# Attention pipeline: output projection delayed by one more head, score lead cut from six to five, PSUM ring and semaphore offsets renumbered

A Trainium2 kernel in raw Bass, reviewed for correctness before it was run.

## The reference

~~~python
import numpy as np
import jax
import jax.numpy as jnp
def _softmax(x, axis=-1):
    return jax.nn.softmax(x, axis=axis)
def _gelu(x):
    return jax.nn.gelu(x, approximate=True)
def _silu(x):
    return jax.nn.silu(x)
def _sigmoid(x):
    return jax.nn.sigmoid(x)
def _layernorm(x, axis=-1, eps=1e-05):
    m = jnp.mean(x, axis=axis, keepdims=True)
    v = jnp.var(x, axis=axis, keepdims=True)
    return (x - m) / jnp.sqrt(v + eps)
def _scatter_add(tgt, idx, src, axis=0):
    return tgt.at[idx].add(src)
def _segment_sum(src, seg, n):
    return jax.ops.segment_sum(src, seg, n)
kernel_name = 'mk_macaron_d1_jaxref_r8_023bc1'
def setup_inputs(seed: int=0):
    np.random.seed(seed)
    _w = jnp.asarray
    def _L0_attn_setup():
        import jax, jax.numpy as jnp
        import numpy as np
        KEY_DIM = 16
        key = jax.random.key(seed)
        k1, k2, k3, k4, k5 = jax.random.split(key, 5)
        B, N, D, H, KD, VD = (2, 256, 128, 16, 16, 64)
        return {'x': jax.random.normal(k1, (B, N, D), dtype=jnp.float32), 'query_proj': jax.random.normal(k2, (H, KD, D), dtype=jnp.float32) * 0.02, 'key_proj': jax.random.normal(k3, (H, KD, D), dtype=jnp.float32) * 0.02, 'value_proj': jax.random.normal(k4, (H, VD, D), dtype=jnp.float32) * 0.02, 'output_proj': jax.random.normal(k5, (D, H, VD), dtype=jnp.float32) * 0.02}
    _L0_attn_in = _L0_attn_setup()
    def _L0_ffn_setup():
        import jax, jax.numpy as jnp
        import numpy as np
        NS, L, H = (8, 256, 128)
        M, E, K = (512, 8, 2)
        EPS = 1e-09
        key = jax.random.key(seed)
        ks = jax.random.split(key, 5)
        s = 0.02
        return {'x': jax.random.normal(ks[0], (NS, L, H), jnp.float32), 'Wr': jax.random.normal(ks[1], (H, E), jnp.float32) * s, 'br': jnp.zeros((E,), jnp.float32), 'W1': jax.random.normal(ks[2], (E, H, M), jnp.float32) * s, 'b1': jnp.zeros((E, M), jnp.float32), 'W2': jax.random.normal(ks[3], (E, M, H), jnp.float32) * s, 'b2': jnp.zeros((E, H), jnp.float32)}
    _L0_ffn_in = _L0_ffn_setup()
    _d = {'L0_attn_x': _L0_attn_in['x'], 'L0_attn_query_proj': _L0_attn_in['query_proj'], 'L0_attn_key_proj': _L0_attn_in['key_proj'], 'L0_attn_value_proj': _L0_attn_in['value_proj'], 'L0_attn_output_proj': _L0_attn_in['output_proj'], 'L0_ffn_Wr': _L0_ffn_in['Wr'], 'L0_ffn_br': _L0_ffn_in['br'], 'L0_ffn_W1': _L0_ffn_in['W1'], 'L0_ffn_b1': _L0_ffn_in['b1'], 'L0_ffn_W2': _L0_ffn_in['W2'], 'L0_ffn_b2': _L0_ffn_in['b2']}
    _x0 = _d['L0_attn_x']
    _d['L0_attn_x'] = jax.random.normal(jax.random.fold_in(jax.random.key(seed), 1), (2, 1024, 128), dtype=_x0.dtype)
    del _x0
    return _d
def reference(L0_attn_x, L0_attn_query_proj, L0_attn_key_proj, L0_attn_value_proj, L0_attn_output_proj, L0_ffn_Wr, L0_ffn_br, L0_ffn_W1, L0_ffn_b1, L0_ffn_W2, L0_ffn_b2):
    def _L0_attn_ref(x, query_proj, key_proj, value_proj, output_proj):
        import jax, jax.numpy as jnp
        import numpy as np
        KEY_DIM = 16
        q = jnp.einsum('bnd,hkd->bnhk', x, query_proj)
        k = jnp.einsum('bnd,hkd->bnhk', x, key_proj)
        v = jnp.einsum('bnd,hvd->bnhv', x, value_proj)
        sim = jnp.einsum('bnkh,bmhk->bnhm', q, k)
        scale = jnp.asarray(1.0 / np.sqrt(KEY_DIM), dtype=sim.dtype)
        attn = jax.nn.softmax(sim * scale, axis=1)
        o = jnp.einsum('bnhm,bmhv->bnhv', attn, v)
        return jnp.einsum('bnhv,dhv->bnd', o, output_proj)
    def _L0_ffn_ref(x, Wr, br, W1, b1, W2, b2):
        import jax, jax.numpy as jnp
        import numpy as np
        NS, L, H = (8, 256, 128)
        M, E, K = (512, 8, 2)
        EPS = 1e-09
        ns, seq, h = x.shape
        flat = x.reshape(-1, h)
        logits = flat @ Wr + br
        probs = jax.nn.softmax(logits, axis=-1)
        vals, idx = jax.lax.top_k(probs, K)
        w = vals / (jnp.sum(vals, axis=-1, keepdims=True) + EPS)
        out_acc = jnp.zeros_like(flat)
        weight_acc = jnp.zeros((flat.shape[0],), flat.dtype)
        for e in range(E):
            we = jnp.sum(w * (idx == e), axis=-1)
            hmid = jax.nn.gelu(flat @ W1[e] + b1[e], approximate=False)
            y = hmid @ W2[e] + b2[e]
            out_acc = out_acc + we[:, None] * y
            weight_acc = weight_acc + we
        out = out_acc / (weight_acc[:, None] + EPS)
        return out.reshape(ns, seq, h)
    x = L0_attn_x
    x = x + 0.5 * _L0_ffn_ref(_layernorm(x, axis=-1), L0_ffn_Wr, L0_ffn_br, L0_ffn_W1, L0_ffn_b1, L0_ffn_W2, L0_ffn_b2)
    x = x + _L0_attn_ref(_layernorm(x, axis=-1), L0_attn_query_proj, L0_attn_key_proj, L0_attn_value_proj, L0_attn_output_proj)
    x = x + 0.5 * _L0_ffn_ref(_layernorm(x, axis=-1), L0_ffn_Wr, L0_ffn_br, L0_ffn_W1, L0_ffn_b1, L0_ffn_W2, L0_ffn_b2)
    return x
_drawn_inputs = setup_inputs
def setup_inputs(seed=0):
    import zlib
    import numpy as np
    out = dict(_drawn_inputs(seed))
    spreads = {'L0_ffn_br': (0.0, 0.1), 'L0_ffn_b1': (0.0, 0.469), 'L0_ffn_b2': (0.0, 0.1)}
    factors = {'L0_attn_query_proj': 8.0,
     'L0_attn_key_proj': 8.0,
     'L0_attn_value_proj': 8.0,
     'L0_attn_output_proj': 8.0}
    for name, (base, spread) in spreads.items():
        noise = np.random.default_rng([zlib.crc32(name.encode()), seed]).standard_normal(out[name].shape)
        drawn = base * np.exp(spread * noise) if base else spread * noise
        out[name] = jnp.asarray(drawn.astype(out[name].dtype))
    for name, factor in factors.items():
        out[name] = (out[name] * factor).astype(out[name].dtype)
    return out
~~~

## The kernel before

This version passed the check below.

Parts that the change does not touch are left out, as marked.

~~~python
import concourse.bass as bass
from concourse import mybir
from contextlib import ExitStack
F32 = mybir.dt.float32
F32R = mybir.dt.float32r
ALU = mybir.AluOpType
ACT = mybir.ActivationFunctionType
AX = mybir.AxisListType
P = 128
D = 128
B, N = 2, 1024
TOK = B * N
NT = TOK // P
GR = TOK // 512
TPG = NT // GR
E, M = 8, 512
MC = M // P
H, KD, VD = 16, 16, 64
QUAD = 4
QUADS = H // QUAD
MT = N // P
LN_EPS = 1e-5
EPS = 1e-9
SCALE = float(KD) ** -0.5
PARTS = 4
C_ID, C_PRI = 0, P
C_W = P + E
def macaron_kernel(nc, x, cst, wqk, wv, wo, wr, br, w1, b1, w2, b2, out):
    ctx = ExitStack()
    with ctx:
        def sem(name):
            return ctx.enter_context(nc.semaphore(name))
        def sb(name, shape, dt, stack=ctx):
            return stack.enter_context(nc.sbuf_tensor(name, shape, dt))
        ps = ctx.enter_context(nc.psum_tensor("ps", [P, 8 * 512], F32))
        def bank(b, n=1):
            return ps[:, b * 512:(b + n) * 512]
        xt = sb("xt", [P, NT, D], F32)
        heads_out = ExitStack()
# ... lines 40 to 79 left out
        RING = 4
        att = ExitStack()
        V = sb("V", [P, NT, H * VD], F32, att)
# ... lines 83 to 87 left out
        aT = sb("aT", [P, TOK], F32, att)
        vs = sb("vs", [P, RING, 2 * VD], F32R, att)
        vsn = sb("vsn", [P, 2, VD], F32, att)
        efn = sb("efn", [P, 2, N], F32, att)
        ef = sb("ef", [P, RING, N], F32, att)
        vq = sb("vq", [P, 2, MT, 2 * VD], F32, att)
        ks = sb("ks", [P, 2, 2, N], F32R, att)
# ... lines 95 to 103 left out
        early.close()
        ehi = sb("ehi", [P, RING, N], F32R, att)
        elo = sb("elo", [P, RING, N], F32R, att)
        att.close()
        qkd = nc.dram_tensor("qk_parts", [2, H, 2, KD, TOK], F32, kind="Internal").ap()
        gd = [nc.dram_tensor(f"gates{f}", [P, P], F32, kind="Internal").ap() for f in range(2)]
# ... lines 110 to 115 left out
        class Norm:
            def __init__(self, k, src):
# ... lines 118 to 128 left out
                self.lo = sem(f"n{k}_lo")
        norms = [Norm(0, None), Norm(1, acc), Norm(2, aT), Norm(3, acc)]
        def back_bank(n, g):
            return g % 2 if n.k == 2 else (4, 5, 0, 1)[g]
        def back_pe(pe, n, g):
            if n.k == 2 and g >= 2:
                pe.wait_ge(n.res, g - 1)
            for t in range(TPG):
# ... lines 137 to 151 left out
        def norm_pe(pe, n, F):
            for g in range(GR + 1):
                if n.k == 2 and g < 2:
                    pe.wait_ge(s_sum, B * QUADS * OUTS + SUM0 - 1 + g)
                    back_pe(pe, n, g + 2)
                if g < GR:
# ... lines 158 to 169 left out
        def norm_pool(pool, n):
            for g in range(GR):
                r = rstd[:, g * TPG:(g + 1) * TPG]
                pool.wait_ge(n.mv, g + 1)
                nc.gpsimd.tensor_scalar(r, mv[:, g * TPG:(g + 1) * TPG, 1], LN_EPS, None, ALU.add).then_inc(n.eps, 1)
                pool.wait_ge(n.eps, g + 1)
                nc.gpsimd.tensor_tensor(r, r, mhalf[:, :], ALU.pow).then_inc(n.rstd, 1)
        def statistics_dve(dve, n, g):
            if n.src is None:
                dve.wait_ge(s_x[g], 16)
            else:
# ... lines 181 to 212 left out
        class Ffn:
            def __init__(self, f, n, after):
# ... lines 215 to 235 left out
                self.gb = [sem(f"f{f}_gb{u}") for u in range(2)]
                self.b1 = [sem(f"f{f}_b1{u}") for u in range(2)]
        ffns = [Ffn(0, norms[0], norms[1]), Ffn(1, norms[2], norms[3])]
        Y0 = A0 = 2
        S0 = L0 = 4
        SKEW = 3
# ... lines 242 to 247 left out
        def load_bias(q, F, e, u):
            q.dma_start(b1_sb[:, u, :], b1[bass.ds(e, 1), :, :].rearrange("a p n -> (a p) n")).then_inc(F.b1[u], 16)
        def first_weights_sync(sp, F):
            for e in range(2):
# ... lines 252 to 286 left out
        def next_expert(i, s):
            return s % GR == 0 and not (isinstance(i, int) and i == E // 2 - 1 and s >= GR)
        def logits_pe(pe, F, g):
            pe.wait_ge(F.n.x32, g + 1)
# ... lines 291 to 294 left out
        def ffn_pe(pe, F):
            pe.wait_ge(F.n.lo, GR)
            def hidden(i, s, mc):
                u, tt = (s // GR) % 2, s % GR
                if tt == 0 and mc == 0:
                    pe.wait_ge(F.wready, i * 2 + (s // GR + 1))
                if not (isinstance(i, int) and i == 0 and s == 0):
                    pe.wait_ge(F.gelu, i * 32 + (4 * s + mc - 3))
                w = slice(mc * P, (mc + 1) * P)
# ... lines 304 to 321 left out
            def body(i, first, last):
                for s in range(2 * GR):
                    if first and s == 2:
                        pe.wait_ge(F.g, 1)
                        nc.tensor.transpose(bank(7)[:, 0:P], gte[:, :, :].rearrange("p e t -> p (e t)"),
                                            ident).then_inc(F.gT, 1)
                    for mc in range(MC):
                        if not (last and s == 2 * GR - 1):
                            hidden(i, s + 1, mc)
                        if first and s == 3 and mc == 0:
                            pe.wait_ge(F.gTs, 1)
                        output(i, s, mc)
# ... lines 334 to 338 left out
        def ffn_act(act, F):
            act.wait_ge(F.sh, 1)
            nc.scalar.activation(pr[:, :, :], pr[:, :, :], ACT.Exp).then_inc(F.ex, 1)
            def front(i, s):
                u = s // GR % 2
                if s % GR == 0:
                    act.wait_ge(F.b1[u], i * 16 + (s // (2 * GR) + 1) * 16)
                for mc in range(MC):
                    act.wait_ge(F.h, i * 32 + (4 * s + mc + 1))
# ... lines 348 to 357 left out
            def body(i, first, last):
                for s in range(2 * GR):
                    if not (last and s == 2 * GR - 1):
                        front(i, s + 1)
                    back(i, s)
            front(0, 0)
            ffn_units(act, body)
        def ffn_pool(pool, F):
# ... lines 366 to 369 left out
            def body(i, first, last):
                for s in range(2 * GR):
# ... lines 372 to 374 left out
                    nc.gpsimd.tensor_tensor(a, a, ysc[:, s % 2, :], ALU.add).then_inc(F.acc, 1)
                    if tt == GR - 2 and not last:
                        pool.wait_ge(F.whi, i * 2 + (s // GR + 3))
                        low_weights(F, s // GR)
# ... lines 379 to 382 left out
        def ffn_dve(dve, F):
# ... lines 384 to 395 left out
            def router():
# ... lines 397 to 402 left out
                def over(t):
                    return t.unsqueeze(2).broadcast_to([P, NT, E])
                dve.wait_ge(F.ex, 1)
                link(nc.vector.tensor_reduce(col[:, :], pr[:, :, :], AX.X, ALU.add))
# ... lines 407 to 441 left out
                for last in range(2):
# ... lines 443 to 446 left out
                    linked()
                    link(nc.vector.tensor_scalar(col[:, :], col[:, :], EPS, None, ALU.add))
                    yield
                    linked()
# ... lines 451 to 457 left out
            def front(i, s, gates=iter(())):
                dve.wait_ge(F.y, i * 8 + (s + Y0 - 1))
                for mc in range(MC):
                    dve.wait_ge(F.gelu, i * 32 + (4 * s + mc + 1))
                    nc.vector.tensor_copy(hhi[:, s % 2, mc, :], hf[:, mc, :]).then_inc(F.hi, 1)
                    next(gates, None)
                    dve.wait_ge(F.hi, i * 32 + (4 * s + mc + 1))
                    nc.vector.tensor_tensor(hlo[:, s % 2, mc, :], hf[:, mc, :], hhi[:, s % 2, mc, :].bitcast(F32),
                                            ALU.subtract).then_inc(F.lo, 1)
                    next(gates, None)
            def back(i, s):
                u, tt = s // GR, s % GR
# ... lines 470 to 473 left out
                nc.vector.scalar_tensor_tensor(ysc[:, s % 2, :], bank(4 + s % 4), b2_sb[:, bass.ds(i * 2 + u, 1)],
                                               gb[:, u, tt * 512:(tt + 1) * 512], ALU.add,
                                               ALU.mult).then_inc(F.scaled, 1)
            def body(i, first, last):
                for s in range(2 * GR):
                    if not (last and s + SKEW >= 2 * GR):
                        front(i, s + SKEW)
                    back(i, s)
            gates = router()
            for _ in range(3):
                next(gates)
            for s in range(SKEW):
                front(0, s, gates)
            for _ in gates:
                pass
            dve.wait_ge(F.gT, 1)
            nc.vector.tensor_copy(gT[:, :], bank(7)[:, 0:P]).then_inc(F.gTs, 1)
            ffn_units(dve, body)
        s_wv = sem("s_wv")
        s_wqk = sem("s_wqk")
        s_whi = sem("s_whi")
        s_wlo = sem("s_wlo")
        s_qk = sem("s_qk")
        s_qkhi = sem("s_qkhi")
        s_qklo = sem("s_qklo")
        s_st = [sem(f"s_st{u}") for u in range(4)]
        s_v = sem("s_v")
        s_va = sem("s_va")
        s_vq = [sem(f"s_vq{u}") for u in range(2)]
        s_k0 = sem("s_k0")
        s_a0 = sem("s_a0")
        s_pair = [sem(f"s_pair{u}") for u in range(2)]
        s_wo = [sem(f"s_wo{u}") for u in range(2)]
        s_s = sem("s_s")
        s_max = sem("s_max")
        s_exp = sem("s_exp")
        s_hi = sem("s_hi")
        s_lo = sem("s_lo")
        s_rs = sem("s_rs")
        s_vsh = sem("s_vsh")
        s_vsl = sem("s_vsl")
        s_vsn = sem("s_vsn")
        s_av = sem("s_av")
        s_avh = sem("s_avh")
        s_o = sem("s_o")
        s_op = sem("s_op")
        s_sum = sem("s_sum")
        EXP0, LO0, AV0, O0, OP0, SUM0 = 3, RING, 8, 2, 4, 3
        STEPS = 4 * MT
        PST = 2 * MT
        CYCLE = 4
        WHOLE = [1]
        SPLIT = [r for r in range(CYCLE) if r not in WHOLE]
        def step(i, b, s):
            return i * STEPS + (b * QUADS * STEPS + s)
        def kind(s):
            return WHOLE if s % CYCLE in WHOLE else SPLIT
        def is_whole(s):
            return kind(s) is WHOLE
        def nth(i, b, s):
            n, per_quad = len(kind(s)), STEPS // CYCLE * len(kind(s))
            return i * per_quad + (b * QUADS * per_quad + s // CYCLE * n + kind(s).index(s % CYCLE))
        def slot_of(s):
            return nth(0, 0, s) % (2 if is_whole(s) else RING)
        def wait_slot(eng, i, b, s):
            used = s - 1
            while kind(used) is not kind(s) or slot_of(used) != slot_of(s):
                used -= 1
            eng.wait_ge(s_av, step(i, b, used + (AV0 + 1)))
        LEAD = 6
        OUTS = STEPS // MT
        def ring_slot(s):
            r = s % STEPS
            return (r + sum(x < r for x in range(LEAD % MT, STEPS, MT))) % 3
        OUT_SLOT = (LEAD % MT + 1) % 3
        def out_bank(i, b, s):
            very_last = isinstance(i, int) and b == B - 1 and s == STEPS + MT - 1
            return 2 * (ring_slot(STEPS - 1) if very_last else OUT_SLOT)
        def out_number(i, b, s):
            return i * OUTS + (b * QUADS * OUTS + (s + 1) // MT - 2)
        ROTATED = range(MT, STEPS + MT)
        def quads(eng, b, body):
            with eng.Fori(0, QUADS - 1) as i:
                body(i, b)
            body(QUADS - 1, b)
        def placed(i, b, s):
            if s >= STEPS and isinstance(i, int) and i == QUADS - 1:
                i, b, s = 0, b + 1, s - STEPS
            return (i, b, s) if b < B else None
        def head(i, b, h):
            return i * 4 + (b * H + h)
        UNITS = [(what, hg, g) for g in range(GR) for what in range(2) for hg in range(2)]
        def att_sync(sp):
            def load_pair(b, j, u):
                cols = slice(b * N, (b + 1) * N)
                for hh in range(2):
                    for part in range(2):
                        rows = slice(hh * 64 + 2 * part * KD, hh * 64 + 2 * (part + 1) * KD)
                        src = qkd[0, bass.ds(j * 2 + hh, 1), part, :, cols].broadcast_to([2, KD, N])
                        sp.dma_start(qs[rows, u, :].bitcast(F32), src).then_inc(s_pair[u], 16)
                    rows = slice(hh * 64, hh * 64 + PARTS * KD)
                    src = qkd[1, bass.ds(j * 2 + hh, 1), :, :, cols].rearrange("a c k n -> (a c k) n")
                    src = src.unsqueeze(0).broadcast_to([2, 2 * KD, N])
                    sp.dma_start(ks[rows, u, hh, :].bitcast(F32), src).then_inc(s_pair[u], 16)
            def load_wo(j, u):
                for part in range(2):
                    sp.dma_start(wo_sb[part * VD:(part + 1) * VD, 2 * u:2 * u + 2, :],
                                 wo[bass.ds(j * 2, 2), :, :].rearrange("a v d -> v a d")).then_inc(s_wo[u], 16)
            def load_values(b, j, u):
                src = V[:, b * MT:(b + 1) * MT, bass.ds(j * (2 * VD), 2 * VD)]
                sp.dma_start(vq[:, u, :, :], src).then_inc(s_vq[u], 16)
            def stage(n):
                what, hg, g = UNITS[n]
                sp.wait_ge(s_qklo, n + 1)
                rows = slice(hg * 8, hg * 8 + 8)
                for part, st in enumerate((sthi, stlo)):
                    dst = qkd[what, rows, part, :, g * 512:(g + 1) * 512]
                    sp.dma_start(dst, st[:, n % 4, :].bitcast(F32)).then_inc(s_st[n % 4], 16)
            early_units = len(UNITS) * 3 // 4
            for n in range(early_units):
                stage(n)
            for u in range(4):
                sp.wait_ge(s_st[u], 32 * len(UNITS) // B // 4)
            sp.wait_ge(s_k0, 1)
            load_pair(0, 0, 0)
            for n in range(early_units, len(UNITS)):
                stage(n)
            load_pair(0, 1, 1)
            sp.wait_ge(s_va, NT)
            for p in range(2):
                load_values(0, p, p)
            for p in range(2):
                load_wo(p, p)
            for u in range(4):
                sp.wait_ge(s_st[u], 32 * len(UNITS) // 4)
            def body(i, b):
                wrapped = isinstance(i, int)
                if wrapped and b == B - 1:
                    return
                for u in range(2):
                    sp.wait_ge(s_s, step(i, b, (u + 1) * PST))
                    if wrapped:
                        load_pair(b + 1, u, u)
                    else:
                        load_pair(b, i * 2 + (u + 2), u)
                    sp.wait_ge(s_av, step(i, b, (u + 1) * PST + AV0))
                    if wrapped:
                        load_values(b + 1, u, u)
                    else:
                        load_values(b, i * 2 + (u + 2), u)
                for u in range(2):
                    sp.wait_ge(s_op, out_number(i, b, (2 * u + 3) * MT - 1) + (1 + OP0))
                    load_wo(u if wrapped else i * 2 + (u + 2), u)
            for b in range(B):
                quads(sp, b, body)
        def att_pe(pe):
            n = norms[1]
            for g in range(2):
                forward_pe(pe, n, g)
            pe.wait_ge(s_wlo, 2)
            def values(unit):
                t, half = divmod(unit, 2)
                if unit >= 2:
                    pe.wait_ge(s_va, unit - 1)
                w = slice(half * 512, (half + 1) * 512)
                cols = slice(t * P, (t + 1) * P)
                o = bank(4 + unit % 2)
                nc.tensor.matmul(o, xlo[:, cols], wvhi[:, w], start=True, stop=False)
                nc.tensor.matmul(o, xhi[:, cols], wvlo[:, w], start=False, stop=False)
                nc.tensor.matmul(o, xhi[:, cols], wvhi[:, w], start=False, stop=True).then_inc(s_v, 1)
            for u, (what, hg, g) in enumerate(UNITS):
                if what == 0 and hg == 0:
                    pe.wait_ge(n.lo, g + 1)
                if u >= 2:
                    pe.wait_ge(s_qklo, u - 1)
                cols = slice(g * 512, (g + 1) * 512)
                w = slice((what * 2 + hg) * P, (what * 2 + hg + 1) * P)
                o = bank(2 + u % 2)
                nc.tensor.matmul(o, wqklo[:, w], xhi[:, cols], start=True, stop=False)
                nc.tensor.matmul(o, wqkhi[:, w], xlo[:, cols], start=False, stop=False)
                nc.tensor.matmul(o, wqkhi[:, w], xhi[:, cols], start=False, stop=True).then_inc(s_qk, 1)
                values(u)
                if u % 4 == 1 and g < 2:
                    forward_pe(pe, n, g + 2)
            for unit in range(len(UNITS), 2 * NT):
                values(unit)
            pe.wait_ge(s_va, 2 * NT)
            pe.wait_ge(s_qklo, len(UNITS))
            def scores(i, b, s):
                if placed(i, b, s) is None:
                    return
                i, b, s = placed(i, b, s)
                p, r = divmod(s, PST)
                hh, m = divmod(r, MT)
                if r == 0:
                    pe.wait_ge(s_pair[p % 2], i * 96 + ((b * QUADS + p // 2) * 96 + 96))
                behind = (s - LEAD) % MT
                if behind == 3:
                    pe.wait_ge(s_sum, out_number(i, b, s - LEAD - 4) + (1 + SUM0))
                else:
                    back = 2 if behind in (1, 2) else 3
                    pe.wait_ge(s_exp, step(i, b, s + (EXP0 + 1 - back)))
                slot = ring_slot(s)
                for half in range(2):
                    last = nc.tensor.matmul(bank(2 * slot + half), ks[:, p % 2, hh, m * P:(m + 1) * P],
                                            qs[:, p % 2, half * 512:(half + 1) * 512], start=True, stop=True)
                last.then_inc(s_s, 1)
            def products(i, b, s):
                if placed(i, b, s) is None:
                    return
                i, b, s = placed(i, b, s)
                r = s % MT
                if is_whole(s):
                    pe.wait_ge(s_exp, step(i, b, s + (1 + EXP0)))
                    pe.wait_ge(s_vsn, nth(i, b, s) + 1)
                else:
                    pe.wait_ge(s_lo, nth(i, b, s) + (1 + LO0))
                    pe.wait_ge(s_vsl, nth(i, b, s) + 1)
                for half in range(2):
                    cols = slice(half * 512, (half + 1) * 512)
                    if r == 0:
                        pe.wait_ge(s_o, head(i, b, s // MT) * 2 + (half + 1))
                    if is_whole(s):
                        n = slot_of(s)
                        last = nc.tensor.matmul(bank(6 + half)[0:VD, :], vsn[:, n, :], efn[:, n, cols],
                                                start=False, stop=False)
                    else:
                        n = slot_of(s)
                        nc.tensor.matmul(bank(6 + half), vs[:, n, :], elo[:, n, cols], start=(r == 0), stop=False)
                        last = nc.tensor.matmul(bank(6 + half), vs[:, n, :], ehi[:, n, cols],
                                                start=False, stop=(r == MT - 1))
                    if half == 0 and r == MT - 1:
                        last.then_inc(s_avh, 1)
                last.then_inc(s_av, 1)
            def outproj(i, b, s):
                p, half = divmod((s + 1) // MT - 2, 2)
                n = out_number(i, b, s)
                used = s + LEAD - 1
                while placed(i, b, used) is None or 2 * ring_slot(used) != out_bank(i, b, s):
                    used -= 1
                pe.wait_ge(s_exp, step(i, b, used + (1 + EXP0)))
                pe.wait_ge(s_o, head(i, b, 2 * p + 1) * 2 + (half + 1 + O0))
                pe.wait_ge(s_wo[p], i * 32 + (b * QUADS + 1) * 32)
                for hh in range(2):
                    last = nc.tensor.matmul(bank(out_bank(i, b, s)), wo_sb[:, 2 * p + hh, :],
                                            oT[:, 2 * p + hh, half * 512:(half + 1) * 512],
                                            start=(hh == 0), stop=(hh == 1))
                last.then_inc(s_op, 1)
            def pe_step(i, b, s, out):
                if s % MT != 0:
                    scores(i, b, s + LEAD)
                products(i, b, s)
                if s % MT == MT - 1:
                    scores(i, b, s + LEAD + 1)
                if s % MT == 0 and out:
                    outproj(i, b, s - 1)
            for s in range(LEAD + 1):
                scores(0, 0, s)
            for s in range(MT + 1):
                pe_step(0, 0, s, False)
            def body(i, b):
                last = isinstance(i, int) and b == B - 1
                for s in ROTATED:
                    if last and s + 1 == STEPS - 2:
                        pe.wait_ge(s_exp, step(i, b, STEPS - 1 + EXP0))
                        for g in range(2):
                            back_pe(pe, norms[2], g)
                    pe_step(i, b, s + 1, True)
            for b in range(B):
                quads(pe, b, body)
        def att_weights_sync(sp):
            sp.dma_start(wqkraw[:, :], wqk).then_inc(s_wqk, 16)
            sp.dma_start(wvraw[:, :], wv).then_inc(s_wv, 16)
        def att_weights_act(act):
            act.wait_ge(s_wqk, 16)
            nc.scalar.activation(wqkhi[:, :], wqkraw[:, :], ACT.Copy).then_inc(s_whi, 1)
            act.wait_ge(s_wv, 16)
            nc.scalar.activation(wvhi[:, :], wvraw[:, :], ACT.Copy).then_inc(s_whi, 1)
        def att_weights_pool(pool):
            pool.wait_ge(s_whi, 1)
            nc.gpsimd.tensor_tensor(wqklo[:, :], wqkraw[:, :], wqkhi[:, :].bitcast(F32), ALU.subtract).then_inc(s_wlo, 1)
            pool.wait_ge(s_whi, 2)
            nc.gpsimd.tensor_tensor(wvlo[:, :], wvraw[:, :], wvhi[:, :].bitcast(F32), ALU.subtract).then_inc(s_wlo, 1)
        def att_act(act):
            for g in range(2):
                high_act(act, norms[1], g)
            def values(unit):
                t, half = divmod(unit, 2)
                act.wait_ge(s_v, unit + 1)
                nc.scalar.activation(V[:, t, half * 512:(half + 1) * 512], bank(4 + unit % 2),
                                     ACT.Copy).then_inc(s_va, 1)
            for n, (what, hg, g) in enumerate(UNITS):
                act.wait_ge(s_qk, n + 1)
                if n >= 4:
                    act.wait_ge(s_st[n % 4], 32 * (n // 4))
                nc.scalar.activation(sthi[:, n % 4, :], bank(2 + n % 2), ACT.Copy,
                                     scale=(SCALE, 1.0)[what]).then_inc(s_qkhi, 1)
                values(n)
                if n % 4 == 1 and g < 2:
                    high_act(act, norms[1], g + 2)
            for unit in range(len(UNITS), 2 * NT):
                values(unit)
            nc.scalar.activation(mark[:, 12:13], ident[:, 0:1], ACT.Copy).then_inc(s_exp, EXP0)
            def exps(i, b, s):
                at = placed(i, b, s)
                if at:
                    i1, b1, s1 = at
                    c = s1 % 8
                    act.wait_ge(s_max, step(i1, b1, s1 + 1))
                    if is_whole(s1):
                        wait_slot(act, i1, b1, s1)
                        e = efn[:, slot_of(s1), :]
                    else:
                        act.wait_ge(s_lo, nth(i1, b1, s1) + 1)
                        e = ef[:, slot_of(s1), :]
                    nc.scalar.activation(e, bank(2 * ring_slot(s1), 2), ACT.Exp, bias=nmax[:, c:c + 1],
                                         accum_out=esum[:, c:c + 1]).then_inc(s_exp, 1)
                if s > 0 and not is_whole(s - 1):
                    i1, b1, s1 = placed(i, b, s - 1)
                    act.wait_ge(s_exp, step(i1, b1, s1 + (1 + EXP0)))
                    wait_slot(act, i1, b1, s1)
                    n = slot_of(s1)
                    nc.scalar.activation(ehi[:, n, :], ef[:, n, :], ACT.Copy).then_inc(s_hi, 1)
# ... lines 797 to 799 left out
            def body(i, b):
                for s in range(STEPS):
                    exps(i, b, s + 1)
            for b in range(B):
                quads(act, b, body)
        def att_dve(dve):
# ... lines 806 to 815 left out
            for u, (what, hg, g) in enumerate(UNITS):
# ... lines 817 to 820 left out
                if u == 1:
                    scaled_dve(dve, n, 3)
                if u % 4 == 2 and g < 2:
                    low_dve(dve, n, g + 2)
            nc.vector.memset(mark[:, 8:9], 0.0).then_inc(s_av, AV0)
            nc.vector.memset(mark[:, 9:10], 0.0).then_inc(s_lo, LO0)
            nc.vector.memset(mark[:, 10:11], 0.0).then_inc(s_op, OP0)
            nc.vector.memset(mark[:, 11:12], 0.0).then_inc(s_o, O0)
            nc.vector.memset(mark[:, 13:14], 0.0).then_inc(s_sum, SUM0)
            def front(i, b, s):
                at = placed(i, b, s)
                if at:
                    i1, b1, s1 = at
                    dve.wait_ge(s_s, step(i1, b1, s1 + 1))
                    nc.vector.tensor_reduce(nmax[:, s1 % 8:s1 % 8 + 1], bank(2 * ring_slot(s1), 2), AX.X, ALU.max,
                                            negate=True).then_inc(s_max, 1)
                def values(i, b, s):
                    h = s // MT
                    return vq[:, h // 2 % 2, s % MT, h % 2 * VD:(h % 2 + 1) * VD]
                one = placed(i, b, s - 1) if s >= 1 else None
                two = placed(i, b, s - 2) if s >= 2 else None
                if one:
                    i1, b1, s1 = one
                    c = s1 % 8
                    dve.wait_ge(s_exp, step(i1, b1, s1 + (1 + EXP0)))
                    nc.vector.reciprocal(rsum[:, c:c + 1], esum[:, c:c + 1]).then_inc(s_rs, 1)
                if two and not is_whole(two[2]):
                    i2, b2, s2 = two
                    c, n = s2 % 8, slot_of(s2)
                    dve.wait_ge(s_vsh, nth(i2, b2, s2) + 1)
                    nc.vector.scalar_tensor_tensor(vs[:, n, VD:2 * VD], values(i2, b2, s2), rsum[:, c:c + 1],
                                                   vs[:, n, 0:VD].bitcast(F32), ALU.mult,
                                                   ALU.subtract).then_inc(s_vsl, 1)
                if one:
                    c = s1 % 8
                    wait_slot(dve, i1, b1, s1)
                    dve.wait_ge(s_rs, step(i1, b1, s1 + 1))
                    if s1 % PST == 0:
                        p1 = s1 // PST
                        dve.wait_ge(s_vq[p1 % 2], i1 * 16 + (b1 * QUADS + p1 // 2 + 1) * 16)
                    if is_whole(s1):
                        dst, done = vsn[:, slot_of(s1), :], s_vsn
                    else:
                        dst, done = vs[:, slot_of(s1), 0:VD], s_vsh
                    nc.vector.tensor_scalar(dst, values(i1, b1, s1), rsum[:, c:c + 1], None,
                                            ALU.mult).then_inc(done, 1)
            AHEAD = 5
            def dve_step(i, b, s, out):
                if s % MT > 2:
                    front(i, b, s + AHEAD)
                if s % MT == MT - 1:
                    at = placed(i, b, s)
                    if at:
                        i1, b1, s1 = at
                        h = s1 // MT
                        dve.wait_ge(s_op, out_number(i1, b1, (h // 2 * 2 + 3 - QUAD) * MT - 1) + (1 + OP0))
                        for half in range(2):
                            if half == 0:
                                dve.wait_ge(s_avh, head(i1, b1, h + 1))
                            else:
                                dve.wait_ge(s_av, step(i1, b1, s1 + (1 + AV0)))
                            nc.vector.tensor_copy(oT[:, h % QUAD, half * 512:(half + 1) * 512],
                                                  bank(6 + half)).then_inc(s_o, 1)
                    for k in range(3):
                        front(i, b, s + AHEAD + 1 + k)
                    if out:
                        n, half = out_number(i, b, s), (s + 1) // MT % 2
                        dve.wait_ge(s_op, n + (1 + OP0))
                        dve.wait_ge(s_sum, n + SUM0)
                        a = aT[:, b * N + half * 512:b * N + (half + 1) * 512]
                        nc.vector.tensor_tensor(a, a, bank(out_bank(i, b, s)), ALU.add).then_inc(s_sum, 1)
            for s in range(AHEAD + 3):
                front(0, 0, s)
            for s in range(MT):
                dve_step(0, 0, s, False)
            def body(i, b):
                last = isinstance(i, int) and b == B - 1
                for s in ROTATED:
                    if last and s == STEPS - 1:
                        for g in range(2):
                            statistics_dve(dve, norms[2], g)
                    if last and s == STEPS + MT - 1:
                        for g in range(2):
                            scaled_dve(dve, norms[2], g)
                    dve_step(i, b, s, True)
            dve.wait_ge(s_a0, 1)
            for b in range(B):
                quads(dve, b, body)
        def att_pool(pool):
            nc.gpsimd.memset(aT[:, :], 0.0).then_inc(s_a0, 1)
            for u in range(4):
                pool.wait_ge(s_st[u], 32 * len(UNITS) // 4)
            def body(i, b):
                for s in range(STEPS):
                    if not is_whole(s):
                        n = slot_of(s)
                        pool.wait_ge(s_hi, nth(i, b, s) + 1)
                        wait_slot(pool, i, b, s)
                        nc.gpsimd.tensor_tensor(elo[:, n, :], ef[:, n, :], ehi[:, n, :].bitcast(F32),
                                                ALU.subtract).then_inc(s_lo, 1)
            for b in range(B):
                quads(pool, b, body)
        block = ctx.enter_context(nc.Block())
        @block.sync
        def _(sp):
            sp.dma_start(xt[:, 0:TPG, :], x_v[0]).then_inc(s_x[0], 16)
            sp.dma_start(consts[:, :], cst).then_inc(s_cst, 16)
            for g in range(1, GR):
                sp.dma_start(xt[:, g * TPG:(g + 1) * TPG, :], x_v[g]).then_inc(s_x[g], 16)
            sp.dma_start(wr_sb[:, :], wr).then_inc(s_cst, 16)
            sp.dma_start(br_sb[:, :], br.unsqueeze(0).broadcast_to([P, E])).then_inc(s_cst, 16)
            sp.dma_start(b2_sb[:, :], b2).then_inc(s_cst, 16)
            first_weights_sync(sp, ffns[0])
            att_weights_sync(sp)
            ffn_sync(sp, ffns[0])
            att_sync(sp)
            for u in range(2):
                sp.wait_ge(s_vq[u], 16 * QUADS * B)
            first_weights_sync(sp, ffns[1])
            sp.wait_ge(s_sum, B * QUADS * OUTS + SUM0)
            for u in range(4):
                sp.wait_ge(s_st[u], 32 * len(UNITS) // 4)
            ffn_sync(sp, ffns[1])
            for g in range(GR):
                sp.wait_ge(norms[3].res, g + 1)
                sp.dma_start(out_v[g], xt[:, g * TPG:(g + 1) * TPG, :]).then_inc(s_out, 16)
            sp.wait_ge(s_out, 16 * GR)
            for F in ffns:
                sp.wait_ge(F.gd, 16)
# ... lines 950 to 990 left out
def kernel(L0_attn_x, L0_attn_query_proj, L0_attn_key_proj, L0_attn_value_proj, L0_attn_output_proj,
# ... lines 992 to 1000 left out
    arrays = {
# ... lines 1002 to 1008 left out
        "w1": L0_ffn_W1,
        "b1": np.asarray(L0_ffn_b1).reshape(E, MC, P).transpose(0, 2, 1),
        "w2": np.asarray(L0_ffn_W2).reshape(E, MC, P, D).transpose(0, 2, 1, 3).reshape(E, P, MC * D),
        "b2": np.asarray(L0_ffn_b2).T,
# ... lines 1013 to 1015 left out
    for name, a in arrays.items():
        a = np.ascontiguousarray(a)
        feed[f"in_{name}"] = a
        args.append(nc.dram_tensor(f"in_{name}", a.shape, F32, kind="ExternalInput").ap())
    args.append(nc.dram_tensor("out_0", (B, N, D), F32, kind="ExternalOutput").ap())
    macaron_kernel(nc, *args)
    return run_bass_kernel_spmd(nc, [feed], core_ids=[0]).results[0]["out_0"]
~~~

## The change

The change runs each half of the output projection eight steps later and ahead of the step's value products, so that the tensor engine finds `oT` and the weights ready and does not stall. Scores now run five steps ahead instead of six, which moves the projection to another slot of the three-slot PSUM ring. `ROTATED`, `out_number`, `SUM0`, the prologue lengths and the `s_op` waits are shifted to match. A new `s_sum` wait covers the tail, where no later score guards the projection bank.

~~~diff
--- before.py
+++ after.py
@@ -517,9 +517,9 @@
         s_avh = sem("s_avh")
         s_o = sem("s_o")
         s_op = sem("s_op")
         s_sum = sem("s_sum")
-        EXP0, LO0, AV0, O0, OP0, SUM0 = 3, RING, 8, 2, 4, 3
+        EXP0, LO0, AV0, O0, OP0, SUM0 = 3, RING, 8, 2, 4, 4
         STEPS = 4 * MT
         PST = 2 * MT
         CYCLE = 4
         WHOLE = [1]
@@ -539,20 +539,20 @@
             used = s - 1
             while kind(used) is not kind(s) or slot_of(used) != slot_of(s):
                 used -= 1
             eng.wait_ge(s_av, step(i, b, used + (AV0 + 1)))
-        LEAD = 6
+        LEAD = 5
         OUTS = STEPS // MT
         def ring_slot(s):
             r = s % STEPS
             return (r + sum(x < r for x in range(LEAD % MT, STEPS, MT))) % 3
         OUT_SLOT = (LEAD % MT + 1) % 3
         def out_bank(i, b, s):
-            very_last = isinstance(i, int) and b == B - 1 and s == STEPS + MT - 1
+            very_last = isinstance(i, int) and b == B - 1 and s == STEPS + 2 * MT - 1
             return 2 * (ring_slot(STEPS - 1) if very_last else OUT_SLOT)
         def out_number(i, b, s):
-            return i * OUTS + (b * QUADS * OUTS + (s + 1) // MT - 2)
-        ROTATED = range(MT, STEPS + MT)
+            return i * OUTS + (b * QUADS * OUTS + (s + 1) // MT - 3)
+        ROTATED = range(2 * MT, STEPS + 2 * MT)
         def quads(eng, b, body):
             with eng.Fori(0, QUADS - 1) as i:
                 body(i, b)
             body(QUADS - 1, b)
@@ -621,9 +621,9 @@
                         load_values(b + 1, u, u)
                     else:
                         load_values(b, i * 2 + (u + 2), u)
                 for u in range(2):
-                    sp.wait_ge(s_op, out_number(i, b, (2 * u + 3) * MT - 1) + (1 + OP0))
+                    sp.wait_ge(s_op, out_number(i, b, (2 * u + 4) * MT - 1) + (1 + OP0))
                     load_wo(u if wrapped else i * 2 + (u + 2), u)
             for b in range(B):
                 quads(sp, b, body)
         def att_pe(pe):
@@ -705,14 +705,16 @@
                     if half == 0 and r == MT - 1:
                         last.then_inc(s_avh, 1)
                 last.then_inc(s_av, 1)
             def outproj(i, b, s):
-                p, half = divmod((s + 1) // MT - 2, 2)
+                p, half = divmod((s + 1) // MT - 3, 2)
                 n = out_number(i, b, s)
                 used = s + LEAD - 1
                 while placed(i, b, used) is None or 2 * ring_slot(used) != out_bank(i, b, s):
                     used -= 1
                 pe.wait_ge(s_exp, step(i, b, used + (1 + EXP0)))
+                if placed(i, b, s) is None and out_bank(i, b, s) == 2 * OUT_SLOT:
+                    pe.wait_ge(s_sum, n + SUM0)
                 pe.wait_ge(s_o, head(i, b, 2 * p + 1) * 2 + (half + 1 + O0))
                 pe.wait_ge(s_wo[p], i * 32 + (b * QUADS + 1) * 32)
                 for hh in range(2):
                     last = nc.tensor.matmul(bank(out_bank(i, b, s)), wo_sb[:, 2 * p + hh, :],
@@ -721,16 +723,16 @@
                 last.then_inc(s_op, 1)
             def pe_step(i, b, s, out):
                 if s % MT != 0:
                     scores(i, b, s + LEAD)
+                elif out:
+                    outproj(i, b, s - 1)
                 products(i, b, s)
                 if s % MT == MT - 1:
                     scores(i, b, s + LEAD + 1)
-                if s % MT == 0 and out:
-                    outproj(i, b, s - 1)
             for s in range(LEAD + 1):
                 scores(0, 0, s)
-            for s in range(MT + 1):
+            for s in range(2 * MT + 1):
                 pe_step(0, 0, s, False)
             def body(i, b):
                 last = isinstance(i, int) and b == B - 1
                 for s in ROTATED:
@@ -872,9 +874,9 @@
                     at = placed(i, b, s)
                     if at:
                         i1, b1, s1 = at
                         h = s1 // MT
-                        dve.wait_ge(s_op, out_number(i1, b1, (h // 2 * 2 + 3 - QUAD) * MT - 1) + (1 + OP0))
+                        dve.wait_ge(s_op, out_number(i1, b1, (h // 2 * 2 + 4 - QUAD) * MT - 1) + (1 + OP0))
                         for half in range(2):
                             if half == 0:
                                 dve.wait_ge(s_avh, head(i1, b1, h + 1))
                             else:
@@ -883,24 +885,24 @@
                                                   bank(6 + half)).then_inc(s_o, 1)
                     for k in range(3):
                         front(i, b, s + AHEAD + 1 + k)
                     if out:
-                        n, half = out_number(i, b, s), (s + 1) // MT % 2
+                        n, half = out_number(i, b, s), ((s + 1) // MT - 3) % 2
                         dve.wait_ge(s_op, n + (1 + OP0))
                         dve.wait_ge(s_sum, n + SUM0)
                         a = aT[:, b * N + half * 512:b * N + (half + 1) * 512]
                         nc.vector.tensor_tensor(a, a, bank(out_bank(i, b, s)), ALU.add).then_inc(s_sum, 1)
             for s in range(AHEAD + 3):
                 front(0, 0, s)
-            for s in range(MT):
+            for s in range(2 * MT):
                 dve_step(0, 0, s, False)
             def body(i, b):
                 last = isinstance(i, int) and b == B - 1
                 for s in ROTATED:
                     if last and s == STEPS - 1:
                         for g in range(2):
                             statistics_dve(dve, norms[2], g)
-                    if last and s == STEPS + MT - 1:
+                    if last and s == STEPS + 2 * MT - 1:
                         for g in range(2):
                             scaled_dve(dve, norms[2], g)
                     dve_step(i, b, s, True)
             dve.wait_ge(s_a0, 1)
~~~

## The check

The check is the build for the chip, then a run in the instruction-level simulator with its race detector on. The run must end, and the outputs must be finite and agree with the reference within bounds. The ways it can end:

A. it passes
B. a data race: two accesses to the same memory (SBUF, PSUM or DRAM) that nothing orders, a PSUM bank conflict among them
C. a semaphore race: a wait that different increments can meet, or an increment or clear that is not ordered with a wait and can change what the wait sees
D. deadlock or hang: instructions wait on each other for ever, whether the build finds the cycle, the simulator stops, or the run times out
E. NaN or inf turns up in an output or on the way
F. wrong values: finite, but they differ from the reference by more than the check allows
G. a read of memory that was never written or still holds another tile's data, or an access out of bounds
H. the build refuses the kernel: no space, an operand or instruction that the hardware rules do not allow, or a check of the builder such as low-precision accumulation
I. the chip stops the program with an error

## The review, before the run

**Numbering.** With `MT = 8` and `STEPS = 32`, the projections are at s = 23, 31, 39, 47. `out_number` gives 0..3 and `divmod((s + 1) // MT - 3, 2)` gives (p, half) = (0,0), (0,1), (1,0), (1,1). The vector engine's `half` agrees. `SUM0 = 4` makes the first add's wait, `n + SUM0`, true at 4. The unissued projections -4..-1 give score waits of 1..4, all met. Safe.

**`oT` and `wo_sb` reuse.** Heads 0/1 of the next quad give h = 4, so `(h // 2 * 2 + 4 - QUAD) * MT - 1` = 31, which is projection 1. Heads 2/3 wait for projection 3 of the previous quad. `load_wo` waits at 31 and 47. Safe.

**Ring in steady state.** The skips follow scores 5, 13, 21 and 29. The period is 36 positions, divisible by 3, so slots line up across quads. A projection's slot was last used by score 3 mod 8, and `used = s + LEAD - 1` finds it (27 for s = 23). The next user is score 0 mod 8 (`behind == 3`), which waits for the matching `s_sum`. Backs of 2 and 3 check out. Safe.

**Deadlock.** Vector step 23 runs `front(31)` before its add.
- `front(31)` needs score 31 (PE step 26), exp 30 and product 24.
- None of these waits for the add; only score 32 does, at PE step 27.
- The later projection 3 delays the sync engine's next pair load to PE step 16 of the next quad, but that pair is first needed at step 27.

No cycle found.

**Indices past 48.** Score 48 gives p = 3, so `p % 2 = 1` and `p // 2 = 1`. The pair and value waits are right.

**Least trusted: bank 0 in the last quad.** `OUT_SLOT = (LEAD % MT + 1) % 3` was 1 (bank 2) and is now 0 (bank 0). `back_bank` is unchanged: `return g % 2 if n.k == 2`. `back_pe(pe, norms[2], g)` for g = 0, 1 therefore still fills banks 0 and 1, before PE step 30 of the last quad. The old projection bank kept clear of these; the new one does not. Two pairs of accesses need ordering.

1. The add of projection 0 against `back_pe(norms[2], 0)`.
   - The add reads bank 0 at the end of vector step 23, after `front(29)`, `front(30)` and `front(31)`.
   - PE's guard before `back_pe` is `pe.wait_ge(s_exp, step(i, b, STEPS - 1 + EXP0))`, which means exp 30 is done. That depends on the maximum from `front(30)`, issued before the add.
   - Products 28 and 29 also need only `front(30)`. Score 32, which would have waited for `s_sum`, is `None` in the tail.
   - Nothing shown makes PE wait for the add. `front(31)` itself waits for exp 30, so the two accesses become ready at about the same time.

2. `statistics_dve(norms[2], 0)` against projection 1.
   - It is placed before vector step 31 and, judging by the `n.res` wait that guards bank reuse, reads the transposes in bank 0.
   - `outproj(31)` at PE step 32 rewrites bank 0. The new guard does not fire, because `placed(i, b, 31)` is not `None`.
   - Its other waits are exp 27, `s_o` of head 1 and `s_wo`. Product 31 waits for `s_vsl` from `front(33)`, at vector step 28, before the statistics.
   - Projection 1 can overwrite the transposes unread.

The Trainium skill's PSUM page says that engines meeting on one bank and quadrant are not arbitrated, so only semaphores could order these. Hidden lines of `back_pe` could hold a wait, but its visible bank guard covers only `g >= 2`, and the second pair would remain.

The tail is otherwise sound: `outproj(39)` waits for `s_sum` at 34, and `outproj(47)` uses bank 4 after exp 31.

**Numerics and shapes.** Unchanged apart from the corruption above. The race detector should report before any value comparison.

A 7%, B 84%, C 1%, D 3%, E 0.5%, F 3%, G 0.5%, H 0.5%, I 0.5%

Forecast: B

## The result

The version failed with a data race.

~~~text
PsumBankConflict: PSUM bank conflict (core 0): PE WRITE(ps) and the earlier DVE READ(ps) both use PSUM bank 0, partitions 0-31, and nothing orders them: the earlier instruction is DVE instruction #1496 and engine PE is only synchronized with DVE instructions through #1492. Two engines may not access one 2048-byte PSUM bank within the same 32-partition quadrant at the same time, reads included and whether or not their bytes overlap (here partitions 0-127 on DVE and 0-127 on PE): the bank is one single-ported RAM per partition and the hardware does not arbitrate. On trn2 the NEFF runs to completion and NRT reports TRAINIUM_NC_ERROR_TYPE_PSUM_COLLISION (NRT_EXEC_COMPLETED_WITH_ERR, code 1004), a colliding read can return corrupted data and a colliding Activation or DVE write is mostly dropped; measured for every pairing of a PE write, an Activation read or write and a DVE read or write in one block, clean across quadrants and across banks. Order the two with a semaphore wait, or put them on different banks. (neuron-cc's scheduler fences such pairs, in a pass concourse does not run; Tile serializes the accesses to each PSUM bank.)
Prior Instruction I-5616 : DVE TensorTensor wait:S[s_sum]>=32 out=[dt.float32@aT_set+1024:[[2048, 128], [1, 512]]] in=[dt.float32@aT_set+1024:[[2048, 128], [1, 512]], dt.float32@ps_set:[[4096, 128], [1, 512]]] op=AluOpType.add  update:S[s_sum]++1
Current Instruction I-9159 :  PE Matmult wait:S[s_exp]>=258 out=[dt.float32@ps_set:[[4096, 128], [1, 128]]] in=[dt.float32@consts_set:[[136, 128], [1, 128]], dt.float32@aT_set:[[2048, 128], [1, 128]]] start_tensor_calc=True stop_tensor_calc=True is_transpose=True tile_size=(128, 128) tile_position=(0, 0) 
~~~

## The repair

A later version passed the same check. Against the failing version:

~~~diff
--- before.py
+++ after.py
@@ -534,19 +534,19 @@
             n, per_quad = len(kind(s)), STEPS // CYCLE * len(kind(s))
             return i * per_quad + (b * QUADS * per_quad + s // CYCLE * n + kind(s).index(s % CYCLE))
         def slot_of(s):
             return nth(0, 0, s) % (2 if is_whole(s) else RING)
         def wait_slot(eng, i, b, s):
             used = s - 1
             while kind(used) is not kind(s) or slot_of(used) != slot_of(s):
                 used -= 1
             eng.wait_ge(s_av, step(i, b, used + (AV0 + 1)))
-        LEAD = 5
+        LEAD = 6
         OUTS = STEPS // MT
         def ring_slot(s):
             r = s % STEPS
             return (r + sum(x < r for x in range(LEAD % MT, STEPS, MT))) % 3
         OUT_SLOT = (LEAD % MT + 1) % 3
         def out_bank(i, b, s):
             very_last = isinstance(i, int) and b == B - 1 and s == STEPS + 2 * MT - 1
             return 2 * (ring_slot(STEPS - 1) if very_last else OUT_SLOT)
         def out_number(i, b, s):
@@ -860,19 +860,19 @@
                     if s1 % PST == 0:
                         p1 = s1 // PST
                         dve.wait_ge(s_vq[p1 % 2], i1 * 16 + (b1 * QUADS + p1 // 2 + 1) * 16)
                     if is_whole(s1):
                         dst, done = vsn[:, slot_of(s1), :], s_vsn
                     else:
                         dst, done = vs[:, slot_of(s1), 0:VD], s_vsh
                     nc.vector.tensor_scalar(dst, values(i1, b1, s1), rsum[:, c:c + 1], None,
                                             ALU.mult).then_inc(done, 1)
-            AHEAD = 5
+            AHEAD = 6
             def dve_step(i, b, s, out):
                 if s % MT > 2:
                     front(i, b, s + AHEAD)
                 if s % MT == MT - 1:
                     at = placed(i, b, s)
                     if at:
                         i1, b1, s1 = at
                         h = s1 // MT
                         dve.wait_ge(s_op, out_number(i1, b1, (h // 2 * 2 + 4 - QUAD) * MT - 1) + (1 + OP0))
~~~

## Which parts matter

Each of these was run through the same check:

- only the part of the repair at lines 543 to 543 (from `LEAD = 5`) of the failing version: passed the check
- only the part of the repair at lines 869 to 869 (from `AHEAD = 5`) of the failing version: deadlocked ("DeadlockException: Deadlock detected! / simulate(): machine quiescent with 10 timeline(s) still parked — deadlock: /   core 0 I-10212: parked on SemWait { wait: SyncWait { sync_type: semaphore, id: 231, ant_name: Some("s_av"), wait_mode: sem_ge_reg, wait_value: None, wait_reg: Some("SP_tmp_311") }, receive_overhead_ns: 0 }")

## Why

**The fault.** `LEAD = 5` changes which PSUM bank the output projection uses. `OUT_SLOT = (LEAD % MT + 1) % 3` gave 1 (bank 2) at a lead of 6 and gives 0 at a lead of 5, so `out_bank` returns bank 0 for all but the very last projection. At the end of attention the tensor engine also runs `back_pe(pe, norms[2], g)` for g = 0 and 1, and `return g % 2 if n.k == 2` puts those transposes in banks 0 and 1. The two uses now share bank 0.

**Reading the message.** The vector add waits for `s_sum` >= 32 and touches `aT` at offset 1024, which is b = 1, half 0. Its wait is `n + SUM0`, so n = 28 = 3 * 4 + 16 + 0. That is projection 0 of the last quad, s = 23. The matmul is a transpose of `aT` columns 0 to 127 waiting for `s_exp` >= 258. The guard before `back_pe` is `step(i, b, STEPS - 1 + EXP0)` = 96 + 128 + 34 = 258, so it is the first transpose of group 0.

**Why nothing orders them.** 258 means that exp 30 is done, which depends on the maximum in `front(30)`. In vector step 23 the add comes after `front(29)`, `front(30)` and `front(31)`. The reciprocal in `front(31)` waits for the same 258, so one increment releases both sides.

The reported numbers fit. `front(31)` issues three instructions before the add: a maximum, a reciprocal and a scale, since step 29 is whole and skips the subtraction. If only compute instructions are counted, an add at #1496 puts the last instruction of `front(30)` at #1492. That is the scale for step 29, which PE observes through `s_vsn` before product 29. The checker says PE is synchronized through #1492.

In the earlier quads the next score in bank 0 protects the add: `behind == 3` waits for `s_sum`. In the last quad that score is 32, `placed` returns `None`, and `scores` returns before the wait. The new guard in `outproj` covers only projections whose own s is past the end, so it does not help here.

**The repair.** `LEAD = 6` alone passed. It puts the projection in bank 2. Banks 0 and 1 are then slot 0, last used by score 30 (`ring_slot(30)` = 33 % 3 = 0), and 258 waits for exactly that score's exp. The two accesses no longer meet in a bank, so this is a cure. The eight-step delay, `SUM0 = 4` and the new guard all stay in the passing version.

`AHEAD = 6` has no part in the cure. With the lead still 5 it deadlocked. By the code, vector step 23 then runs `front(32)` before its add, and `front(32)` waits for score 32. On PE, score 32 has `behind` = 27 % 8 = 3 and waits for the `s_sum` of that add. This first bites at n = 0, whose add must bring `s_sum` to 5; earlier waits ask for at most 4. At a lead of 6, score 32 has `behind` 2 and waits for exp 30 (and its `s_pair` load), not for `s_sum`. The tool line shows only the sync engine parked on `s_av`, so this cycle is read from the code.

**Not settled.** The run stopped at its first conflict, so it does not show whether `outproj(31)` would also have overwritten bank 0 before `statistics_dve` read it. Keeping the lead at 5 and waiting for the add's `s_sum` before `back_pe` was not run.

## On a chip

Yes, where the two accesses overlap in time: the Trainium skill's PSUM page says that two engines on one bank and quadrant at once are not arbitrated, that the run ends with status 1004 and that the colliding read can return wrong data. By the code, a transpose could also land before the add has read projection 0, which would put wrong sums into `aT`; that was not run.

## The review in hindsight

The review was right, and it named the pair that the tool reported first. The deciding step was to recompute a derived constant after the lead changed and compare it with a bank assignment outside the diff: "`OUT_SLOT = (LEAD % MT + 1) % 3` was 1 (bank 2) and is now 0 (bank 0). `back_bank` is unchanged".

It then asked what PE had observed of the vector engine. It found that the `s_exp` guard and products 28 and 29 reach only `front(30)`, which agrees with the tool's #1492. It also saw that score 32, the usual carrier of the `s_sum` wait, is `None` in the tail.

Its second pair, the statistics against projection 1, is neither confirmed nor refuted, because the run stopped at the first conflict. No real flaw shows in the argument.

## What to carry to other kernels

When a pipeline lead changes, recompute every slot and bank derived from it, and compare them with fixed bank numbers used elsewhere, the code that follows the loop included. At the end of a software pipeline, look for waits that sit inside work which is no longer issued: the protection they gave to a shared bank disappears with them. A look-ahead on one engine is tied to the lead on the other: here `AHEAD = 6` deadlocked with `LEAD = 5`, and passed together with `LEAD = 6`.
